# A change to a kernel

A Trainium2 kernel in raw Bass. Each change is traced through the code before it is run; then its result is given, and at the end why.

## The inputs

From the reference program:

~~~python
kernel_name = 'mk_decoder_postln_d2_seqx_r8_4f80f4'
~~~

The reference program's inputs, by name, type and shape:

~~~text
x: float32 [4, 256, 128]
ctx_1024: float32 [4, 256, 128]
L0_attn_w_in: float32 [128, 128]
L0_attn_w_x: float32 [128, 96]
L0_attn_w_dt: float32 [64, 128]
L0_attn_b_dt: float32 [128]
L0_attn_A_log: float32 [128, 16]
L0_attn_Dp: float32 [128]
L0_xattn_wq_w: float32 [128, 1024]
L0_xattn_wq_b: float32 [1024]
L0_xattn_wk_w: float32 [128, 1024]
L0_xattn_wk_b: float32 [1024]
L0_xattn_wv_w: float32 [128, 1024]
L0_xattn_wv_b: float32 [1024]
L0_xattn_mk: float32 [1, 128, 1024]
L0_xattn_mv: float32 [1, 128, 1024]
L0_xattn_wo_w: float32 [1024, 128]
L0_xattn_wo_b: float32 [128]
L0_ffn_in_proj_w: float32 [384, 128]
L0_ffn_in_proj_b: float32 [384]
L0_ffn_out_w: float32 [128, 128]
L0_ffn_out_b: float32 [128]
L0_ffn_ln1_g: float32 [128]
L0_ffn_ln1_b: float32 [128]
L0_ffn_router_w: float32 [8, 128]
L0_ffn_router_b: float32 [8]
L0_ffn_w1: float32 [8, 128, 128]
L0_ffn_b1: float32 [8, 128]
L0_ffn_w2: float32 [8, 128, 128]
L0_ffn_b2: float32 [8, 128]
L0_ffn_ln2_g: float32 [128]
L0_ffn_ln2_b: float32 [128]
L1_attn_gamma_in: float32 [128]
L1_attn_Wq: float32 [128, 1024]
L1_attn_Wk: float32 [128, 1024]
L1_attn_Wv: float32 [128, 1024]
L1_attn_gnn_w: float32 [2, 64, 64]
L1_attn_gnn_b: float32 [2, 64]
L1_attn_lin_w: float32 [64, 64]
L1_attn_lin_b: float32 [64]
L1_attn_Wo: float32 [1024, 128]
L1_attn_gamma_out: float32 [128]
L1_xattn_Wq: float32 [128, 128]
L1_xattn_bq: float32 [128]
L1_xattn_Wk: float32 [128, 128]
L1_xattn_bk: float32 [128]
L1_xattn_Wv: float32 [128, 128]
L1_xattn_bv: float32 [128]
L1_xattn_Wo: float32 [128, 128]
L1_xattn_bo: float32 [128]
L1_ffn_w1: float32 [512, 128]
L1_ffn_conv_w: float32 [512, 1, 3]
L1_ffn_conv_b: float32 [512]
L1_ffn_w2: float32 [128, 512]
~~~

## The kernel

This version passes the check below. Parts that the changes do not touch are left out, as marked.

~~~python
from contextlib import ExitStack
import concourse.bass as bass
from concourse import mybir
F32 = mybir.dt.float32
BF16 = mybir.dt.bfloat16
F16 = mybir.dt.float16
U32 = mybir.dt.uint32
ALU = mybir.AluOpType
ACT = mybir.ActivationFunctionType
AX = mybir.AxisListType
ds = bass.ds
P = 128
BATCH, SEQ, D = 4, 256, 128
TOK = BATCH * SEQ
TILES = TOK // P
BANK = 512
EPS = 1e-5
class Tally:
    def __init__(self, engine, sem, before=0):
        self.engine, self.sem, self.n, self.before = engine, sem, 0, before
    def add(self, instruction):
        instruction.then_inc(self.sem, 1)
        self.n += 1
    def settle(self):
        self.engine.wait_ge(self.sem, self.before + self.n)
    def step(self, instruction):
        self.add(instruction)
        self.settle()
class Resources:
    def __init__(self, nc, ctx, sems, tag):
        self.nc, self.ctx, self.sems, self.tag = nc, ctx, sems, tag
    def sb(self, name, shape, dt=F32):
        return self.ctx.enter_context(self.nc.sbuf_tensor(name, shape, dt))
    def sem(self, name):
        self.sems.append(self.nc.alloc_semaphore(name=f"{self.tag}_{name}"))
        return self.sems[-1]
class Weights:
# ... lines 38 to 40 left out
    def sb(self, name, shape):
        return self.ctx.enter_context(self.nc.sbuf_tensor(name, shape, F32))
    def load(self, sp):
        for dst, src in self.pairs:
# ... lines 45 to 55 left out
        self.x, self.xt = r.sb("x_rows", [P, TILES, D]), r.sb("x_cols", [P, TOK])
        self.ct = r.sb("ctx_cols", [P, TOK])
        self.ident, self.ones_row = r.sb("identity", [P, P]), r.sb("ones_row", [1, P])
        self.psum = ctx.enter_context(nc.psum_tensor("banks", [P, 8, BANK], F32))
def halves(ap):
    return ap.rearrange("p (h n) -> p h n", h=2)
def transpose_rows(nc, pe, src, src_ready, ident, banks, done):
    for t in range(TILES):
        if src_ready is not None:
            pe.wait_ge(src_ready[0], src_ready[1](t))
        ins = nc.tensor.transpose(banks[t // 4][:, (t % 4) * P:(t % 4 + 1) * P], src[:, t, :], ident)
        if t % 4 == 3:
            ins.then_inc(done, 1)
class NormBuffers:
    def __init__(self, r, tag):
        self.stats, self.mv = r.sb(f"{tag}_stats", [P, TILES, 6]), r.sb(f"{tag}_mean_var", [P, TILES, 2])
        self.ve, self.sd = r.sb(f"{tag}_var_eps", [P, TILES]), r.sb(f"{tag}_std", [P, TILES])
        self.rstd, self.shift = r.sb(f"{tag}_rstd", [P, TILES]), r.sb(f"{tag}_shift", [P, TILES])
        self.var_ready, self.sd_ready = r.sem(f"{tag}_var_ready"), r.sem(f"{tag}_sd_ready")
        self.scale_ready = r.sem(f"{tag}_scale_ready")
def norm_stats(nc, tally, b, rows):
    for t in range(TILES):
        tally.add(nc.vector.bn_stats(b.stats[:, t, :], rows[:, t, :]))
    tally.settle()
    for t in range(TILES):
        tally.add(nc.vector.bn_aggr(b.mv[:, t, :], b.stats[:, t, :]))
    tally.settle()
    nc.vector.tensor_scalar(b.ve[:], b.mv[:, :, 1], EPS, None, ALU.add).then_inc(b.var_ready, 1)
# ... lines 84 to 104 left out
DT_RANK, STATES = 64, 16
DT_MIN, DT_MAX = 0.001, 0.1
def selective_scan(nc, g, a):
    with ExitStack() as ctx:
        FIRST = 3
# ... lines 110 to 119 left out
        parts = r.sb("row_parts", [96, 1, TOK], BF16)
# ... lines 121 to 138 left out
        rsd = r.sb("ssm_rows", [P, TILES, D])
        nb = NormBuffers(r, "ssm_norm")
        loaded = {k: r.sem(f"loaded_{k}") for k in ("x", "ctx", "w", "small")}
        const_done, xt_psum, xt_ready, ct_psum, ct_ready = (r.sem(n) for n in (
            "const_done", "xt_psum", "xt_ready", "ct_psum", "ct_ready"))
# ... lines 144 to 152 left out
        dve_steps, act_steps, pool_steps, c_taken = (r.sem(n) for n in ("dve_steps", "act_steps", "pool_steps", "c_taken"))
        b_taken, skip_ready, inp_parts_last, soft_begun, dt_begun, inp_last_ready, half_summed = (r.sem(n) for n in (
            "b_taken", "skip_ready", "inp_parts_last", "soft_begun", "dt_begun", "inp_last_ready", "half_summed"))
        bank = [g.psum[:, i, :] for i in range(8)]
        pair = [g.psum[:, 2 * i:2 * i + 2, :] for i in range(4)]
        sums = bank[4:6]
        cols = lambda h: slice(h * BANK, (h + 1) * BANK)
# ... lines 160 to 414 left out
HEADS, DK, MEM = 16, 64, 128
PAIRS = HEADS // 2
KEYS = SEQ + MEM
KT = KEYS // P
QT = SEQ // P
VW = DK + 1
UNITS = 2 * BATCH
class MemoryWeights(Weights):
    def __init__(self, nc, ctx, a):
        super().__init__(nc, ctx, "xattn")
        self.w, self.wo = self.sb("xattn_w", [P, 3, HEADS * DK]), self.sb("wo", [P, PAIRS, D])
        self.bv, self.bo = self.sb("bv_all_rows", [P, HEADS * DK]), self.sb("bo_all_rows", [P, D])
        self.bqk = self.sb("bq_bk_cols", [P, 2, PAIRS])
        self.mk, self.mv = self.sb("mk_rows", [P, HEADS * DK]), self.sb("mv_rows", [P, HEADS, DK])
# ... lines 429 to 436 left out
        half = lambda name, shape: ctx.enter_context(nc.sbuf_tensor(name, shape, F16))
# ... lines 438 to 440 left out
        self.mk_hi, self.max_col = half("mk_cols_hi", [P, PAIRS, P]), [half(f"max_cols{i}", [P, P]) for i in range(2)]
        self.ident_h, self.ones, self.part_64 = (half(n, [P, P]) for n in ("identity_h", "xm_ones", "xm_64th"))
        self.high, self.wqk_lo_ready, self.wv_lo_ready, self.ct_lo_ready = (nc.alloc_semaphore(name=f"xattn_{n}") for n in (
            "high_parts", "wqk_lo_ready", "wv_lo_ready", "ct_lo_ready"))
        self.const_done, self.mk_psum, self.mk_hi_ready = (nc.alloc_semaphore(name=f"xattn_{n}") for n in (
# ... lines 446 to 473 left out
        w, w_hi, wo, bo, bv, mk, mv, bqk = given.w, given.w_hi, given.wo, given.bo, given.bv, given.mk, given.mv, given.bqk
        ct_hi, bv_parts = given.ct_hi, given.bv_parts
        w_lo, ct_lo, mk_hi, max_col = given.w_lo, given.ct_lo, given.mk_hi, given.max_col
        ident_h, ones, part_64 = given.ident_h, given.ones, given.part_64
# ... lines 478 to 490 left out
        rsum = [r.sb(f"x_inv_sums{i}", [P, 2]) for i in range(2)]
        on = [r.sb(f"out_normal{i}", [P, QT, HEADS, DK]) for i in range(2)]
        ont = [r.sb(f"out_cols{i}", [P, PAIRS, P]) for i in range(2)]
        rsd = r.sb("xattn_rows", [P, TILES, D])
        nb = NormBuffers(r, "xattn_norm")
        xt_psum, x_hi_ready, x_lo_ready, mk_lo_ready, x_biased = (r.sem(n) for n in (
            "xt_psum", "x_hi_ready", "x_lo_ready", "mk_lo_ready", "x_biased"))
        wqk_lo_ready, ct_lo_ready = given.wqk_lo_ready, given.ct_lo_ready
        bv_lo_ready, mv_hi_ready, mv_lo_ready, v_ones = (r.sem(n) for n in (
            "bv_lo_ready", "mv_hi_ready", "mv_lo_ready", "v_ones"))
        qk_psum, qk_hi_ready, qk_lo_ready, v_psum, v_hi_ready, v_lo_ready = (r.sem(n) for n in (
            "qk_psum", "qk_hi_ready", "qk_lo_ready", "v_psum", "v_hi_ready", "v_lo_ready"))
        rows_done, max_ready, max_turned, max_row_ready, scored, exp_ready, hi_ready, lo_ready = (r.sem(n) for n in (
            "rows_done", "max_ready", "max_turned", "max_row_ready", "scored", "exp_ready", "hi_ready", "lo_ready"))
        pv_done, rsum_ready, on_ready, on_turned, ont_ready, last_cols, y_psum, y_ready, steps_done = (r.sem(n) for n in (
            "pv_done", "rsum_ready", "on_ready", "on_turned", "ont_ready", "last_cols", "y_psum", "y_ready", "steps_done"))
        bank = [g.psum[:, i, :] for i in range(8)]
        row_banks, o_bank, qk_bank = g.psum[:, 0:2, :], bank[6], bank[7]
# ... lines 509 to 521 left out
        ring = [("x", 0), ("mk", 0)]
# ... lines 523 to 526 left out
        place = {what: s for s, what in enumerate(ring)}
        freed = {"x": (x_lo_ready, lambda i: 2), "mk": (mk_lo_ready, lambda i: 1), "unit": (hi_ready, lambda i: i + 1),
                 "v": (v_lo_ready, lambda i: i + 1), "turn": (ont_ready, lambda i: i + 1), "out": (y_ready, lambda i: i + 1)}
        banks_of = lambda what: g.psum[:, 2 + 2 * (place[what] % 2):4 + 2 * (place[what] % 2), :]
        flat = lambda z: z.rearrange("p h n -> p (h n)")
        block = ctx.enter_context(nc.Block())
        def wait_free(engine, what):
            s = place[what]
            if s >= 2:
                kind, i = ring[s - 2]
                engine.wait_ge(freed[kind][0], freed[kind][1](i))
# ... lines 538 to 549 left out
            def split_low(n):
                pool.wait_ge(hi_ready, n + 1)
                if n >= 3:
                    pool.wait_ge(pv_done, n - 2)
                nc.gpsimd.tensor_tensor(flat(e_lo[n % 3][:]), flat(e[n % 2][:]), flat(e_hi[n % 3][:]), ALU.subtract)\
                    .then_inc(lo_ready, 1)
# ... lines 556 to 665 left out
            def turn_out(t):
                wait_free(pe, ("turn", t))
                pe.wait_ge(on_ready, PAIRS * QT * (t // QT) + PAIRS * QT - QT + 1 + t % QT)
                for c in range(PAIRS):
                    ins = nc.tensor.transpose(banks_of(("turn", t))[:, c // 4, (c % 4) * P:(c % 4 + 1) * P],
                                              on[t // QT % 2][:, t % QT, 2 * c:2 * c + 2, :].rearrange("p h d -> p (h d)"),
                                              g.ident[:])
                    if c % 4 == 3:
                        ins.then_inc(on_turned, 1)
            def output(t):
                wait_free(pe, ("out", t))
                if t < LAST:
                    pe.wait_ge(ont_ready, t + 1)
                for c in range(PAIRS):
                    if t >= LAST and c % 4 == 0:
                        pe.wait_ge((ont_ready, last_cols)[c // 4], t + 1 if c == 0 else t - LAST + 1)
                    ins = nc.tensor.matmul(banks_of(("out", t))[:, 0, 0:D], ont[t % 2][:, c, :], wo[:, c, :],
                                           start=(c == 0), stop=(c == PAIRS - 1))
                ins.then_inc(y_psum, 1)
# ... lines 685 to 721 left out
            def exps(n):
                act.wait_ge(scored, n + 1)
                if n >= 2:
                    act.wait_ge(lo_ready, n - 1)
                if n >= 3:
                    act.wait_ge(pv_done, n - 2)
                nc.scalar.activation(e_hi[n % 3][:], banks_of(("unit", n))[:, :, 0:KEYS], ACT.Exp, scale=DK ** -0.5)
                nc.scalar.activation(e[n % 2][:], banks_of(("unit", n))[:, :, 0:KEYS], ACT.Exp, scale=DK ** -0.5)\
                    .then_inc(hi_ready, 1)
# ... lines 731 to 734 left out
            def copy_turned(t):
                act.wait_ge(on_turned, 2 * t + 2)
                if t >= 2:
                    act.wait_ge(y_psum, t - 1)
                nc.scalar.copy(ont[t % 2][:].rearrange("p (f c) m -> p f (c m)", f=2), banks_of(("turn", t)))\
                    .then_inc(ont_ready, 1)
# ... lines 741 to 775 left out
            def maxima(n):
                dve.wait_ge(rows_done, n + 1)
                if n >= 1:
                    dve.wait_ge(max_turned, n)
                nc.vector.tensor_reduce(max_col[n % 2][:].rearrange("p (h n) -> p h n", h=2)[:, :, 0],
                                        row_banks[:, :, 0:KEYS], AX.X, ALU.max, negate=True).then_inc(max_ready, 1)
# ... lines 782 to 799 left out
                nc.vector.tensor_copy(ont[t % 2][:, 4:8, :].rearrange("p c m -> p (c m)"), banks_of(("turn", t))[:, 1, :])\
# ... lines 801 to 807 left out
            def residual(t):
                dve.wait_ge(y_psum, t + 1)
                if t == 0:
                    dve.wait_ge(x_biased, 1)
                nc.vector.tensor_tensor(rsd[:, t, :], banks_of(("out", t))[:, 0, 0:D], g.x[:, t, :], ALU.add).then_inc(y_ready, 1)
                dve.wait_ge(y_ready, t + 1)
                steps.step(nc.vector.bn_stats(nb.stats[:, t, :], rsd[:, t, :]))
                steps.add(nc.vector.bn_aggr(nb.mv[:, t, :], nb.stats[:, t, :]))
# ... lines 816 to 848 left out
EXPERTS = 8
# ... lines 850 to 886 left out
        rsd = r.sb("ffn_rows", [P, TILES, D])
# ... lines 888 to 894 left out
        place = r.sb("best_places", [P, TILES, 8], U32)
# ... lines 896 to 902 left out
        nb = NormBuffers(r, "ffn_norm")
        x_biased, const_done, xt_psum, xt_ready, qkv_psum, qkv_ready = (r.sem(n) for n in (
            "x_biased", "const_done", "xt_psum", "xt_ready", "qkv_psum", "qkv_ready"))
        sub_ready, exp_ready, mixed_ready, mixed_psum, ont_ready, y_psum = (r.sem(n) for n in (
            "sub_ready", "exp_ready", "mixed_ready", "mixed_psum", "ont_ready", "y_psum"))
# ... lines 908 to 1155 left out
GHEADS, GK = 16, 64
GPAIRS = GHEADS // 2
# ... lines 1158 to 1183 left out
def graph_attention(nc, g, a):
    with ExitStack() as ctx:
# ... lines 1186 to 1189 left out
        GT = 2 * QT
        GU = 2 * GPAIRS
        HALF = GHEADS // 2
# ... lines 1193 to 1251 left out
        V_BANK = (6, 2, 3, 7, 4, 5, 6, 7)
# ... lines 1253 to 1331 left out
        def _(pe):
# ... lines 1333 to 1462 left out
            def propagate_feats(ch, t, i):
                b, s = t // 2, t % 2
                for half in range(2):
                    ring = i + half
                    fill_ring(ch, ring)
                    for hh in range(HALF):
                        head = HALF * half + hh
# ... lines 1470 to 1472 left out
            def chunk(ch):
# ... lines 1474 to 1490 left out
                def turn_out(k, t):
                    pe.wait_ge(on_ready, GU * ch + GPAIRS * (t // 2 + 1))
                    turn_wide(ch, k, on, t)
# ... lines 1494 to 1567 left out
        def _(act):
# ... lines 1569 to 1583 left out
            def values_high(ch, n):
                t, half = v_group(n)
                act.wait_ge(v_psum, 8 * ch + n + 1)
                nc.scalar.copy(v_hi[:, t, half_heads(half), 0:GK], heads(bank[V_BANK[n]])).then_inc(v_hi_ready, 1)
            def exps(n):
                act.wait_ge(max_ready, n + 1)
                if n >= 2:
                    act.wait_ge(turned, n - 1)
                    act.wait_ge(prod_ready, n - 1)
                for h in range(2):
                    for s, lo, hi in ((0, 0, 2 * P), (1, 2 * P, CK)):
                        ins = nc.scalar.activation(e[n % 2][:, h, lo:hi], bank[2 * (n % 2) + h][:, lo:hi], ACT.Exp,
                                                   bias=negmax[n % 2][:, s, h:h + 1])
                ins.then_inc(exp_ready, 1)
            def split_high(n):
                act.wait_ge(turned, n + 1)
                nc.scalar.copy(et_hi[:, n % GU], two_banks[2][:, :, 0:CK]).then_inc(et_hi_ready, 1)
            def copy_out(n):
                act.wait_ge(pv_done, n + 1)
                if n >= 3:
                    act.wait_ge(on_ready, n - 2)
                nc.scalar.copy(o_raw[n % 3][:].rearrange("p s h w -> p (s h w)"), bank[6][:, 0:4 * GW])\
                    .then_inc(o_ready, 1)
# ... lines 1607 to 1673 left out
        def _(dve):
# ... lines 1675 to 1693 left out
            def copy_values(ch, n):
                t, half = v_group(n)
# ... lines 1696 to 1698 left out
                nc.vector.tensor_copy(v[:, t, half_heads(half), :], heads(bank[V_BANK[n]])).then_inc(v_ready, 1)
            def maxima(n):
                dve.wait_ge(scored, n + 1)
                sb = two_banks[n % 2]
                nc.vector.tensor_reduce(negmax[n % 2][:, 0, :], sb[:, :, 0:2 * P], AX.X, ALU.max, negate=True)
                nc.vector.tensor_reduce(negmax[n % 2][:, 1, :], sb[:, :, 2 * P:CK], AX.X, ALU.max, negate=True)\
                    .then_inc(max_ready, 1)
            def split_low(n):
                dve.wait_ge(et_hi_ready, n + 1)
                nc.vector.tensor_tensor(et_lo[:, n % GU], two_banks[2][:, :, 0:CK], et_hi[:, n % GU], ALU.subtract)\
                    .then_inc(et_lo_ready, 1)
            def sum_diagonal(n):
                b, c = (n % GU) // GPAIRS, n % GPAIRS
                dve.wait_ge(prod_ready, n + 1)
                nc.vector.tensor_reduce(diag[:, 2 * b:2 * b + 2, 2 * c:2 * c + 2].rearrange("p s h -> p h s"),
                                        prod[n % 2][:], AX.X, ALU.add).then_inc(diag_ready, 1)
            def inverse_sums(n):
                b, c = (n % GU) // GPAIRS, n % GPAIRS
                dve.wait_ge(o_ready, n + 1)
                nc.vector.reciprocal(rsum[:, 2 * b:2 * b + 2, 2 * c:2 * c + 2], o_raw[n % 3][:, :, :, GK])\
                    .then_inc(rsum_ready, 1)
# ... lines 1720 to 1724 left out
            def take_feats(ch, t, i):
                for half in range(2):
                    ring, some = i + half, half_heads(half)
                    dve.wait_ge(filled, 24 * ch + ring + 1)
# ... lines 1729 to 1747 left out
            def chunk(ch):
# ... lines 1749 to 1767 left out
                dve.wait_ge(diag_ready, first + GU)
                dve.wait_ge(rsum_ready, first + GU)
# ... lines 1770 to 1813 left out
                nc.vector.tensor_tensor(y[:, GT * ch:GT * ch + GT, :], bank[7].rearrange("p (t c) -> p t c", c=D),
                                        const_rows[:].unsqueeze(1).broadcast_to([P, GT, D]), ALU.add)\
                    .then_inc(y_ready, 1)
# ... lines 1817 to 1822 left out
            dve.wait_ge(y_ready, 2)
            norm_stats(nc, ends, nb, y)
            norm_scale(nc, dve, ends, nb, 2)
            norm_apply(nc, ends, nb, y, xh)
            ends.step(nc.vector.tensor_tensor(xh[:], xh[:], gamma_out[:].unsqueeze(1).broadcast_to([P, TILES, D]),
                                              ALU.mult))
            ends.step(nc.vector.tensor_tensor(xh[:], xh[:], g.x[:], ALU.add))
            norm_stats(nc, ends, nb, xh)
            norm_scale(nc, dve, ends, nb, 3)
            norm_apply(nc, ends, nb, xh, g.x, VECTOR_TILES)
NHEADS, NK = 16, 8
NW = NK + 1
class NarrowWeights(Weights):
    def __init__(self, nc, ctx, a):
        super().__init__(nc, ctx, "narrow")
        self.w, self.bqk = self.sb("n_w", [P, 4, D]), self.sb("n_bqk", [P, 2])
        self.bv, self.bo = self.sb("n_bv", [P, D]), self.sb("n_bo", [P, D])
        self.pairs = [(self.w[:, j, :], a[f"L1_xattn_W{name}"]) for j, name in enumerate("qkvo")] + [
            (self.bqk[:, 0:1], a["L1_xattn_bq"]), (self.bqk[:, 1:2], a["L1_xattn_bk"]),
            (self.bv[:], every_row(a["L1_xattn_bv"])), (self.bo[:], every_row(a["L1_xattn_bo"])),
        ]
def narrow_attention(nc, g, a):
    with ExitStack() as ctx:
# ... lines 1846 to 2026 stand in the diff
            steps = Tally(dve, dve_steps)
# ... lines 2028 to 2094 stand in the diff
CHUNKS = HID // P
MAGIC = 1.5 * 2 ** 23
LEAST = 1e-5
class QuantisedWeights(Weights):
    def __init__(self, nc, ctx, a):
        super().__init__(nc, ctx, "qffn")
        self.w1, self.w2 = self.sb("w1_cols", [P, HID]), self.sb("w2_cols", [P, HID])
        self.taps, self.cb = self.sb("taps", [P, CHUNKS, 3]), self.sb("conv_bias", [P, CHUNKS])
        self.pairs = [
            (self.w1[:], a["L1_ffn_w1"]), (self.w2[:].rearrange("p (c n) -> p c n", c=CHUNKS), a["L1_ffn_w2"]),
            (self.taps[:], a["L1_ffn_conv_w"]), (self.cb[:], a["L1_ffn_conv_b"]),
        ]
def quantised_ffn(nc, g, a):
    with ExitStack() as ctx:
        r = Resources(nc, ctx, g.sems, "qffn")
        given = g.quantised
# ... lines 2111 to 2119 left out
        scale = r.sb("row_scale", [P, TILES])
        back = r.sb("row_back", [P, TILES])
        xq = r.sb("x_quant", [P, TILES, D])
        xqt = r.sb("x_quant_cols", [P, TOK])
        conv = [r.sb(f"conv{i}", [P, TOK]) for i in range(2)]
        act_cols = r.sb("silu_cols", [P, CHUNKS, TOK])
# ... lines 2126 to 2131 left out
        rsd = r.sb("f_rows", [P, TILES, D])
# ... lines 2133 to 2135 left out
        xt_psum, xt_ready, h_psum, mid_ready, conv_ready, silu_ready = (r.sem(n) for n in (
            "xt_psum", "xt_ready", "h_psum", "mid_ready", "conv_ready", "silu_ready"))
        g_psum, rounded_ready, hq_ready, hq_psum, hqt_ready, y_psum = (r.sem(n) for n in (
            "g_psum", "rounded_ready", "hq_ready", "hq_psum", "hqt_ready", "y_psum"))
        dve_steps, pool_steps = (r.sem(n) for n in (
            "dve_steps", "pool_steps"))
        bank = [g.psum[:, i, :] for i in range(8)]
        pair = [g.psum[:, 2 * i:2 * i + 2, :] for i in range(4)]
        block = ctx.enter_context(nc.Block())
        @block.gpsimd
        def _(pool):
# ... lines 2147 to 2149 left out
            nc.gpsimd.affine_select(out=ident_b[:], in_=ident_b[:], compare_op=ALU.not_equal, fill=1.0, base=0,
                                    pattern=[[-1, P]], channel_multiplier=1).then_inc(const_done, 1)
        @block.tensor
        def _(pe):
# ... lines 2154 to 2159 left out
            pe.wait_ge(xt_ready, 2)
# ... lines 2161 to 2176 left out
            for grp in range(2):
                pe.wait_ge(hq_ready, grp + 1)
                for t in range(4):
                    for c in range(CHUNKS):
                        dst = bank[2 * grp + t // 2].bitcast(BF16)[:, (t % 2) * HID + c * P:(t % 2) * HID + (c + 1) * P]
# ... lines 2182 to 2184 left out
            for t in range(TILES):
# ... lines 2186 to 2190 left out
                if t % 4 == 3:
                    ins.then_inc(y_psum, 1)
        @block.scalar
        def _(act):
            act.wait_ge(xt_psum, 1)
            nc.scalar.copy(xqt[:, 0:BANK], bank[4]).then_inc(xt_ready, 1)
            given.wait(act)
            for c in range(CHUNKS):
# ... lines 2199 to 2201 left out
                nc.scalar.activation(halves(conv[c % 2][:]), pair[c % 2], ACT.Identity, scale=taps[:, c, 1:2],
                                     bias=cb[:, c:c + 1]).then_inc(mid_ready, 1)
# ... lines 2204 to 2215 left out
        def _(dve):
# ... lines 2217 to 2257 left out
            for grp in range(2):
                cols = slice(4 * grp, 4 * grp + 4)
# ... lines 2260 to 2339 left out
~~~

## The check

Each version is built for the chip and then run in the instruction-level simulator with its race detector on. The run must end, and the outputs must be finite and agree with the reference within bounds. A version can fail by a data race, a semaphore race, a deadlock, NaN or inf, wrong values, a read of memory that it has not written, or a refusal by the build. The simulator fills memory that was never written with NaN and refuses most reads of bytes that still belong to an earlier tile. The race detector takes semaphore waits and drains, with what follows from them, as order. Queue order serves between TensorE's matmuls and transposes, except in the row-tile case below; on another engine it does not order a compute instruction's write after an earlier compute instruction's read, whatever the distance. It also counts as data races, when nothing orders them, two engines on one PSUM bank and 32-partition quadrant, reads included; two matmuls from different row tiles of one tiling mode into one bank and quadrant; and two Pool instructions in which different Q7 cores both read or both write the same 16 partitions, the cores being counted from each operand's start partition. A wait on an engine's compute instruction covers its earlier compute instructions. Most reads of SBUF or PSUM bytes last written under another tensor's name are refused, padding included.

## Change 1, to the kernel above

~~~diff
--- before.py
+++ after.py
@@ -1846,181 +1846,227 @@
         r = Resources(nc, ctx, g.sems, "narrow")
         given = g.narrow
         w, bqk, bv, bo = given.w, given.bqk, given.bv, given.bo
-        sel = r.sb("head_rows", [P, NHEADS])
-        q, k = r.sb("nq_cols", [P, TOK]), r.sb("nk_cols", [P, TOK])
-        q_parts = [r.sb(f"nq_part{i}", [P, TOK], F16) for i in range(2)]
-        k_parts = [r.sb(f"nk_part{i}", [P, TOK], F16) for i in range(2)]
-        qm = [[r.sb(f"nq_head{i}_part{j}", [P, TOK], F16) for j in range(2)] for i in range(2)]
-        v = r.sb("n_value_rows", [P, TILES, NHEADS, NK])
-        v_both = r.sb("n_values_parts", [P, TILES, NHEADS, 2, NW], F16)
-        v_flat = v_both[:].rearrange("p t h y w -> p (t h y w)")
-        v_parts = [v_both[:, :, :, y, :] for y in range(2)]
-        e = [r.sb(f"n_probs{i}", [P, QT, SEQ]) for i in range(2)]
-        et = [[r.sb(f"n_probs_cols{i}_part{j}", [P, QT, SEQ], F16) for j in range(2)] for i in range(2)]
-        negmax = [r.sb(f"n_negmax{i}", [P, QT]) for i in range(4)]
-        o_both = r.sb("n_out_raw", [P, TILES, NHEADS, 2, NW])
-        o_heads = o_both[:].rearrange("p t h y w -> p t (h y w)")
-        o = r.sb("n_out_sum", [P, TILES * NHEADS, NW])
-        rsum = r.sb("n_rsum", [P, TILES, NHEADS])
+        GROUPS, GH = NHEADS // 4, 4
+        QUADS, STEPS = BATCH * GROUPS, 2 * BATCH * GROUPS
+        TERMS = 3 * NK
+        saved = nc.dram_tensor("narrow_parts", [2, 2, 2, P, BANK], F16, kind="Internal").ap()
+        parts = [[r.sb(f"n{name}_parts{half}", [P, 2, BANK], F16) for half in range(2)] for name in "qk"]
+        op = [[r.sb(f"n{name}_terms{half}", [P, GROUPS, BANK], F16) for half in range(2)] for name in "qk"]
+        v = r.sb("n_values", [P, TILES * NHEADS * NW + 32])
+        v_heads = v[:, 0:TILES * NHEADS * NW].rearrange("p (t h w) -> p t h w", t=TILES, w=NW)
+        e = [r.sb(f"n_probs{i}", [P, 2, QT, SEQ]) for i in range(4)]
+        max_col = [r.sb(f"n_max_cols{i}", [P, 2, QT]) for i in range(2)]
+        diag = [r.sb(f"n_max_diag{i}", [P, 2, QT, P], F16) for i in range(3)]
+        ident_h, ones_h = r.sb("n_identity_h", [P, P], F16), r.sb("n_ones_h", [P, P], F16)
+        oc = [r.sb(f"n_out_turned{i}", [P, SEQ]) for i in range(2)]
+        rsum = [r.sb(f"n_rsum{i}", [P, QT, GH]) for i in range(2)]
         on = r.sb("n_out", [P, TILES, D])
         ont = r.sb("n_out_cols", [P, TILES, P])
         rsd = r.sb("n_rows", [P, TILES, D])
         nb = NormBuffers(r, "narrow_norm")
-        x_biased, sel_ready, xt_psum, xt_ready, q_psum, q_ready = (r.sem(n) for n in (
-            "x_biased", "sel_ready", "xt_psum", "xt_ready", "q_psum", "q_ready"))
-        k_ready, v_psum, v_ready, v_ones, qm_ready, scored = (r.sem(n) for n in (
-            "k_ready", "v_psum", "v_ready", "v_ones", "qm_ready", "scored"))
-        max_ready, exp_ready, turned, et_hi_ready, et_lo_ready, pv_done = (r.sem(n) for n in (
-            "max_ready", "exp_ready", "turned", "et_hi_ready", "et_lo_ready", "pv_done"))
-        o_ready, on_ready, on_turned, ont_ready, y_psum, dve_steps = (r.sem(n) for n in (
-            "o_ready", "on_ready", "on_turned", "ont_ready", "y_psum", "dve_steps"))
-        pool_steps, q_hi_ready, k_hi_ready, v_hi_ready, lo_ready = (r.sem(n) for n in (
-            "pool_steps", "q_hi_ready", "k_hi_ready", "v_hi_ready", "lo_ready"))
-        PARTS = ((0, 0), (1, 0), (0, 1))
+        x_biased, consts_ready, v_ones, xt_psum, xt_ready = (r.sem(n) for n in (
+            "x_biased", "consts_ready", "v_ones", "xt_psum", "xt_ready"))
+        q_psum, k_psum, v_psum, q_hi_ready, k_hi_ready, v_ready = (r.sem(n) for n in (
+            "q_psum", "k_psum", "v_psum", "q_hi_ready", "k_hi_ready", "v_ready"))
+        parts_ready = [r.sem(f"{name}_parts_ready") for name in "qk"]
+        parts_saved = [[r.sem(f"{name}_parts_saved{half}") for half in range(2)] for name in "qk"]
+        terms_ready = [r.sem(f"terms_ready{half}") for half in range(2)]
+        rows_done, max_ready, diag_ready, scored, exp_ready, pv_done = (r.sem(n) for n in (
+            "rows_done", "max_ready", "diag_ready", "scored", "exp_ready", "pv_done"))
+        oc_ready, oc_turned, rsum_ready, on_ready, on_turned, ont_ready = (r.sem(n) for n in (
+            "oc_ready", "oc_turned", "rsum_ready", "on_ready", "on_turned", "ont_ready"))
+        y_psum, y_ready, dve_steps = (r.sem(n) for n in ("y_psum", "y_ready", "dve_steps"))
         bank = [g.psum[:, i, :] for i in range(8)]
-        pair = [g.psum[:, 2 * i:2 * i + 2, :] for i in range(4)]
-        score_bank = [bank[0], bank[1], bank[4], bank[5]]
-        HUNITS = 2 * BATCH
+        rows_pair, q_pair, k_pair, v_pair = (g.psum[:, i:i + 2, :] for i in (0, 2, 4, 6))
+        score_pair = [q_pair, k_pair]
+        o_bank, turn_bank = bank[6], bank[7]
+        place = lambda n: (n // 2 // GROUPS, n // 2 % GROUPS, n % 2)
+        half_of = lambda b: b // 2
+        tokens = lambda b: slice(b % 2 * SEQ, b % 2 * SEQ + SEQ)
+        head_rows = lambda hp, h: slice(32 * (2 * hp + h), 32 * (2 * hp + h) + TERMS)
+        turn_after = {2 * GROUPS * b + 2 * GROUPS + 3: b for b in range(BATCH)}
+        output_after = {2 * GROUPS * b + 2 * GROUPS + 5: b for b in range(BATCH)}
+        END = max(output_after) + 1
+        ring = []
+        for n in range(END):
+            if n % 2 == 0 and 0 <= (n - 4) // 2 < QUADS:
+                ring.append(("quad", (n - 4) // 2))
+            if n in turn_after:
+                ring.append(("turn", turn_after[n]))
+            if n in output_after:
+                ring.append(("out", output_after[n]))
+        freed = {"quad": (on_ready, lambda i: i + 1), "turn": (ont_ready, lambda i: i + 1),
+                 "out": (y_ready, lambda i: QT * (i + 1))}
         block = ctx.enter_context(nc.Block())
+        def wait_free(engine, what):
+            at = ring.index(what)
+            if at >= 1:
+                kind, i = ring[at - 1]
+                engine.wait_ge(freed[kind][0], freed[kind][1](i))
         @block.sync
         def _(sp):
+            for half in range(2):
+                for j in range(2):
+                    sp.wait_ge(parts_ready[j], half + 1)
+                    sp.dma_start(saved[j, half].rearrange("y p n -> p y n"), parts[j][half][:])\
+                        .then_inc(parts_saved[j][half], 16)
+                for j in range(2):
+                    sp.wait_ge(parts_saved[j][half], 16)
+                    for t in range(3):
+                        y = int(t == 1 + j)
+                        for i in range(GH):
+                            sp.dma_start(op[j][half][32 * i + t * NK:32 * i + (t + 1) * NK, :, :],
+                                         saved[j, half, y].rearrange("(g i d) n -> i d g n", g=GROUPS, d=NK)[i])\
+                                .then_inc(terms_ready[half], 16)
             g.quantised.load(sp)
         @block.gpsimd
         def _(pool):
-            steps = Tally(pool, pool_steps)
-            nc.gpsimd.memset(v_parts[0][:, :, :, NK], 1.0).then_inc(v_ones, 1)
-            nc.gpsimd.memset(v_parts[1][:, :, :, NK], 0.0).then_inc(v_ones, 1)
-            steps.step(nc.gpsimd.memset(sel[:], 1.0))
-            steps.step(nc.gpsimd.affine_select(out=sel[:], in_=sel[:], compare_op=ALU.is_ge, fill=0.0, base=0,
-                                               pattern=[[-NK, NHEADS]], channel_multiplier=1))
-            nc.gpsimd.affine_select(out=sel[:], in_=sel[:], compare_op=ALU.is_ge, fill=0.0, base=NK - 1,
-                                    pattern=[[NK, NHEADS]], channel_multiplier=-1).then_inc(sel_ready, 1)
-            pool.wait_ge(v_hi_ready, 1)
-            nc.gpsimd.tensor_tensor(v_parts[1][:, :, :, 0:NK], v[:], v_parts[0][:, :, :, 0:NK], ALU.subtract)\
-                .then_inc(lo_ready, 1)
-            pool.wait_ge(lo_ready, 3)
-            pool.wait_ge(sel_ready, 1)
-            def mask_queries(head, i):
-                for part in range(2):
-                    nc.gpsimd.tensor_tensor(qm[i][part][:], q_parts[part][:],
-                                            sel[:, ds(head, 1)].broadcast_to([P, TOK]), ALU.mult).then_inc(qm_ready, 1)
-            mask_queries(0, 0)
-            mask_queries(1, 1)
+            nc.gpsimd.memset(v_heads[:, :, :, NK], 1.0).then_inc(v_ones, 1)
+            nc.gpsimd.memset(v[:, TILES * NHEADS * NW:], 0.0).then_inc(v_ones, 1)
+            nc.gpsimd.memset(ones_h[:], 1.0).then_inc(consts_ready, 1)
+            nc.gpsimd.tensor_copy(ident_h[:], g.ident[:]).then_inc(consts_ready, 1)
             given.wait(pool)
             pool.wait_ge(xt_psum, 2)
             add_bias(nc, g.x, bo).then_inc(x_biased, 1)
-            with pool.Fori(0, NHEADS // 2 - 1) as p:
-                for h in range(2):
-                    pool.wait_ge(scored, HUNITS * p + BATCH * (h + 1))
-                    mask_queries(2 * p + 2 + h, h)
+            pool.wait_ge(consts_ready, 2)
+            def spread_maxima(n):
+                pool.wait_ge(max_ready, n + 1)
+                if n >= 3:
+                    pool.wait_ge(scored, n - 2)
+                flat = lambda z: z.rearrange("p h q n -> p (h q) n")
+                nc.gpsimd.tensor_tensor(flat(diag[n % 3][:]), ident_h[:].unsqueeze(1).broadcast_to([P, 2 * QT, P]),
+                                        max_col[n % 2][:].rearrange("p h q -> p (h q)").unsqueeze(2)
+                                        .broadcast_to([P, 2 * QT, P]), ALU.mult).then_inc(diag_ready, 1)
+            for n in range(STEPS):
+                spread_maxima(n)
         @block.tensor
         def _(pe):
             transpose_rows(nc, pe, g.x, None, g.ident[:], bank[0:2], xt_psum)
             given.wait(pe)
-            for j in range(2):
-                nc.tensor.matmul(bank[4 + j], w[:, 1, :], g.ct[:, j * BANK:(j + 1) * BANK], start=True, stop=True)
+            for half in range(2):
+                cols = slice(half * BANK, (half + 1) * BANK)
+                pe.wait_ge(xt_ready, half + 1)
+                nc.tensor.matmul(q_pair[:, half, :], w[:, 0, :], g.xt[:, cols], start=True, stop=True).then_inc(q_psum, 1)
+                nc.tensor.matmul(k_pair[:, half, :], w[:, 1, :], g.ct[:, cols], start=True, stop=True).then_inc(k_psum, 1)
             for t in range(TILES):
-                ins = nc.tensor.matmul(bank[6 + t // 4][:, (t % 4) * D:(t % 4 + 1) * D], g.ct[:, t * P:(t + 1) * P],
+                ins = nc.tensor.matmul(v_pair[:, t // 4, (t % 4) * D:(t % 4 + 1) * D], g.ct[:, t * P:(t + 1) * P],
                                        w[:, 2, :], start=True, stop=True)
             ins.then_inc(v_psum, 1)
-            pe.wait_ge(xt_ready, 2)
-            for j in range(2):
-                ins = nc.tensor.matmul(bank[2 + j], w[:, 0, :], g.xt[:, j * BANK:(j + 1) * BANK], start=True, stop=True)
-            ins.then_inc(q_psum, 1)
-            pe.wait_ge(v_ready, 1)
-            pe.wait_ge(v_ones, 2)
-            pe.wait_ge(lo_ready, 3)
-            def scores(b, h, i):
+            def row_scores(n):
+                b, c, hp = place(n)
+                if n >= 1:
+                    pe.wait_ge(max_ready, n)
+                if n in (0, STEPS // 2):
+                    pe.wait_ge(terms_ready[half_of(b)], 16 * 2 * 3 * GH)
+                queries, keys, at = op[0][half_of(b)], op[1][half_of(b)], tokens(b)
                 for qt in range(QT):
-                    at = b * SEQ + qt * P
-                    for n, (x, y) in enumerate(PARTS):
-                        ins = nc.tensor.matmul(score_bank[i][:, qt * SEQ:(qt + 1) * SEQ], qm[h][x][:, at:at + P],
-                                               k_parts[y][:, b * SEQ:(b + 1) * SEQ], start=(n == 0), stop=(n == 2))
+                    for h in range(2):
+                        part = head_rows(hp, h)
+                        ins = nc.tensor.matmul(rows_pair[:, h, qt * SEQ:(qt + 1) * SEQ],
+                                               queries[part, c, at.start + qt * P:at.start + (qt + 1) * P],
+                                               keys[part, c, at], start=True, stop=True)
+                ins.then_inc(rows_done, 1)
+            def scores(n):
+                b, c, hp = place(n)
+                if n == 0:
+                    pe.wait_ge(parts_ready[0], 2)
+                if n == 1:
+                    pe.wait_ge(parts_ready[1], 2)
+                if n >= 2:
+                    pe.wait_ge(exp_ready, n - 1)
+                dst, at = score_pair[n % 2], tokens(b)
+                queries, keys = op[0][half_of(b)], op[1][half_of(b)]
+                for kt in range(2):
+                    for h in range(2):
+                        part = head_rows(hp, h)
+                        nc.tensor.matmul(dst[:, h, kt * SEQ:(kt + 1) * SEQ],
+                                         keys[part, c, at.start + kt * P:at.start + (kt + 1) * P], queries[part, c, at],
+                                         start=(kt == 0), stop=False, skip_group_check=True)
+                pe.wait_ge(diag_ready, n + 1)
+                for h in range(2):
+                    for kt in range(2):
+                        ins = nc.tensor.matmul(dst[:, h, kt * SEQ:(kt + 1) * SEQ], ones_h[:],
+                                               diag[n % 3][:, h, :, :].rearrange("p q n -> p (q n)"),
+                                               start=False, stop=True, skip_group_check=True)
                 ins.then_inc(scored, 1)
-            def turn(u, i):
-                pe.wait_ge(exp_ready, u + 1)
+            def values(u):
+                b, c = u // GROUPS, u % GROUPS
+                pe.wait_ge(exp_ready, 2 * u + 2)
+                if u == 0:
+                    pe.wait_ge(v_ready, 2)
+                    pe.wait_ge(v_ones, 2)
+                else:
+                    pe.wait_ge(oc_ready, u)
+                for kt in range(2):
+                    for j in range(GH):
+                        head = ((2 * b + kt) * NHEADS + GH * c + j) * NW
+                        ins = nc.tensor.matmul(o_bank[32 * j:32 * (j + 1), 0:SEQ], v[:, head:head + 32],
+                                               e[(2 * u + j // 2) % 4][:, j % 2, kt, :], start=(kt == 0), stop=(kt == 1))
+                ins.then_inc(pv_done, 1)
+            def turn_quad(u):
+                wait_free(pe, ("quad", u))
+                if u == 0:
+                    pe.wait_ge(v_ready, 2)
+                pe.wait_ge(oc_ready, u + 1)
                 for qt in range(QT):
-                    for kt in range(2):
-                        ins = nc.tensor.transpose(bank[2 + i][:, (2 * qt + kt) * P:(2 * qt + kt + 1) * P],
-                                                  e[i][:, qt, kt * P:(kt + 1) * P], g.ident[:])
-                ins.then_inc(turned, 1)
-            def values(u, p, b, h, i):
-                pe.wait_ge(et_lo_ready, u + 1)
-                for qt in range(QT):
-                    for kt in range(2):
-                        head = ds(((QT * b + kt) * NHEADS + h) * 2 * NW + p * (4 * NW), 2 * NW)
-                        for x in range(2):
-                            ins = nc.tensor.matmul(bank[6 + i][:, qt * 2 * NW:(qt + 1) * 2 * NW],
-                                                   et[i][x][:, qt, kt * P:(kt + 1) * P], v_flat[:, head],
-                                                   start=(kt == 0 and x == 0), stop=(kt == 1 and x == 1))
-                ins.then_inc(pv_done, 1)
-            def pair_steps(p, first, more):
-                for j in range(HUNITS):
-                    u, n = HUNITS * p + j, (j + 1) % HUNITS
-                    h, b = n // BATCH, n % BATCH
-                    if j + 1 < HUNITS or more:
-                        if b == 0:
-                            pe.wait_ge(qm_ready, 4 * (p if n else p + 1) + 2 * h + 2)
-                        scores(b, h, n % 4)
-                    if not (first and j < 1):
-                        turn(u - 1, (j - 1) % 2)
-                    if not (first and j < 2):
-                        jj = (j - 2) % HUNITS
-                        values(u - 2, p if j >= 2 else p - 1, jj % BATCH, jj // BATCH, j % 2)
-            pe.wait_ge(qm_ready, 2)
-            scores(0, 0, 0)
-            pair_steps(0, True, True)
-            with pe.Fori(1, NHEADS // 2 - 1) as p:
-                pair_steps(p, False, True)
-            pair_steps(NHEADS // 2 - 1, False, False)
-            last = NHEADS // 2 * HUNITS
-            turn(last - 1, 1)
-            values(last - 2, NHEADS // 2 - 1, BATCH - 2, 1, 0)
-            values(last - 1, NHEADS // 2 - 1, BATCH - 1, 1, 1)
-            pe.wait_ge(on_ready, 1)
-            transpose_rows(nc, pe, on, None, g.ident[:], bank[2:4], on_turned)
-            pe.wait_ge(ont_ready, 2)
-            for t in range(TILES):
-                y = bank[t // 4][:, (t % 4) * D:(t % 4 + 1) * D]
-                ins = nc.tensor.matmul(y, ont[:, t, :], w[:, 3, :], start=True, stop=True)
-            ins.then_inc(y_psum, 1)
+                    ins = nc.tensor.transpose(turn_bank[:, qt * P:(qt + 1) * P], oc[u % 2][:, qt * P:(qt + 1) * P], g.ident[:])
+                ins.then_inc(oc_turned, 1)
+            def turn_out(b):
+                wait_free(pe, ("turn", b))
+                pe.wait_ge(on_ready, GROUPS * (b + 1))
+                for i in range(QT):
+                    ins = nc.tensor.transpose(turn_bank[:, i * P:(i + 1) * P], on[:, QT * b + i, :], g.ident[:])
+                ins.then_inc(on_turned, 1)
+            def output(b):
+                wait_free(pe, ("out", b))
+                pe.wait_ge(ont_ready, b + 1)
+                for i in range(QT):
+                    ins = nc.tensor.matmul(turn_bank[:, i * D:(i + 1) * D], ont[:, QT * b + i, :], w[:, 3, :],
+                                           start=True, stop=True)
+                ins.then_inc(y_psum, 1)
+            row_scores(0)
+            row_scores(1)
+            for n in range(END):
+                if n + 2 < STEPS:
+                    row_scores(n + 2)
+                if n < STEPS:
+                    scores(n)
+                if n % 2 == 1 and 0 <= (n - 3) // 2 < QUADS:
+                    values((n - 3) // 2)
+                if n % 2 == 0 and 0 <= (n - 4) // 2 < QUADS:
+                    turn_quad((n - 4) // 2)
+                if n in turn_after:
+                    turn_out(turn_after[n])
+                if n in output_after:
+                    output(output_after[n])
         @block.scalar
         def _(act):
             act.wait_ge(xt_psum, 1)
             nc.scalar.copy(g.xt[:, 0:BANK], bank[0]).then_inc(xt_ready, 1)
             given.wait(act)
-            act.wait_ge(v_psum, 1)
-            nc.scalar.activation(halves(k[:]), pair[2], ACT.Identity, bias=bqk[:, 1:2]).then_inc(k_ready, 1)
-            nc.scalar.activation(halves(k_parts[0][:]), pair[2], ACT.Identity, bias=bqk[:, 1:2]).then_inc(k_hi_ready, 1)
-            act.wait_ge(v_ready, 1)
-            nc.scalar.copy(v_parts[0][:, :, :, 0:NK], v[:]).then_inc(v_hi_ready, 1)
-            act.wait_ge(q_ready, 1)
-            nc.scalar.copy(q_parts[0][:], q[:]).then_inc(q_hi_ready, 1)
-            def exps(u, i, k, first):
-                act.wait_ge(max_ready, u + 1)
-                if not first:
-                    act.wait_ge(turned, u - 1)
-                for qt in range(QT):
-                    ins = nc.scalar.activation(e[i][:, qt, :], score_bank[k][:, qt * SEQ:(qt + 1) * SEQ], ACT.Exp,
-                                               bias=negmax[k][:, qt:qt + 1])
-                ins.then_inc(exp_ready, 1)
-            def split_high(u, i, first):
-                act.wait_ge(turned, u + 1)
-                if not first:
-                    act.wait_ge(pv_done, u - 1)
-                nc.scalar.copy(et[i][0][:].rearrange("p q n -> p (q n)"), bank[2 + i]).then_inc(et_hi_ready, 1)
-            def pair_steps(p, first):
-                for j in range(HUNITS):
-                    u = HUNITS * p + j
-                    exps(u, j % 2, j % 4, first and j < 2)
-                    if not (first and j < 1):
-                        split_high(u - 1, (j - 1) % 2, first and j < 3)
-            pair_steps(0, True)
-            with act.Fori(1, NHEADS // 2) as p:
-                pair_steps(p, False)
-            split_high(NHEADS // 2 * HUNITS - 1, 1, False)
-            act.wait_ge(on_turned, 1)
-            nc.scalar.copy(ont[:, 0:4, :].rearrange("p t c -> p (t c)"), bank[2]).then_inc(ont_ready, 1)
+            for half in range(2):
+                act.wait_ge(q_psum, half + 1)
+                nc.scalar.activation(parts[0][half][:, 0, :], q_pair[:, half, :], ACT.Identity, bias=bqk[:, 0:1])\
+                    .then_inc(q_hi_ready, 1)
+                act.wait_ge(k_psum, half + 1)
+                nc.scalar.activation(parts[1][half][:, 0, :], k_pair[:, half, :], ACT.Identity, bias=bqk[:, 1:2])\
+                    .then_inc(k_hi_ready, 1)
+            def exps(n):
+                act.wait_ge(scored, n + 1)
+                if n >= 4:
+                    act.wait_ge(pv_done, (n - 4) // 2 + 1)
+                nc.scalar.activation(e[n % 4][:].rearrange("p h k n -> p h (k n)"), score_pair[n % 2], ACT.Exp,
+                                     scale=NK ** -0.5).then_inc(exp_ready, 1)
+            def copy_quad(u):
+                act.wait_ge(pv_done, u + 1)
+                if u >= 2:
+                    act.wait_ge(oc_turned, u - 1)
+                nc.scalar.copy(oc[u % 2][:], o_bank[:, 0:SEQ]).then_inc(oc_ready, 1)
+            for n in range(2 * QUADS + 3):
+                if n < STEPS:
+                    exps(n)
+                if n % 2 == 1 and n >= 3:
+                    copy_quad((n - 3) // 2)
             norm_finish(nc, act, nb, 1, rsd, g.x)
         @block.vector
         def _(dve):
@@ -2028,67 +2074,64 @@
             dve.wait_ge(xt_psum, 2)
             nc.vector.tensor_copy(g.xt[:, BANK:], bank[1]).then_inc(xt_ready, 1)
             given.wait(dve)
+            for half in range(2):
+                dve.wait_ge(q_hi_ready, half + 1)
+                nc.vector.scalar_tensor_tensor(parts[0][half][:, 1, :], q_pair[:, half, :], bqk[:, 0:1],
+                                               parts[0][half][:, 0, :], ALU.add, ALU.subtract).then_inc(parts_ready[0], 1)
+                dve.wait_ge(k_hi_ready, half + 1)
+                nc.vector.scalar_tensor_tensor(parts[1][half][:, 1, :], k_pair[:, half, :], bqk[:, 1:2],
+                                               parts[1][half][:, 0, :], ALU.add, ALU.subtract).then_inc(parts_ready[1], 1)
             dve.wait_ge(v_psum, 1)
-            for t in range(TILES):
-                ins = nc.vector.tensor_tensor(v[:, t].rearrange("p h d -> p (h d)"),
-                                              bank[6 + t // 4][:, (t % 4) * D:(t % 4 + 1) * D], bv[:], ALU.add)
-            ins.then_inc(v_ready, 1)
-            dve.wait_ge(q_psum, 1)
-            nc.vector.tensor_scalar(halves(q[:]), pair[1], bqk[:, 0:1], NK ** -0.5, ALU.add, ALU.mult)\
-                .then_inc(q_ready, 1)
-            dve.wait_ge(k_ready, 1)
-            dve.wait_ge(k_hi_ready, 1)
-            nc.vector.tensor_tensor(k_parts[1][:], k[:], k_parts[0][:], ALU.subtract).then_inc(lo_ready, 1)
-            dve.wait_ge(q_ready, 1)
-            dve.wait_ge(q_hi_ready, 1)
-            nc.vector.tensor_tensor(q_parts[1][:], q[:], q_parts[0][:], ALU.subtract).then_inc(lo_ready, 1)
-            def maxima(u, i):
-                dve.wait_ge(scored, u + 1)
-                nc.vector.tensor_reduce(negmax[i][:], score_bank[i].rearrange("p (q n) -> p q n", q=QT), AX.X, ALU.max,
+            for half in range(2):
+                nc.vector.tensor_tensor(v_heads[:, 4 * half:4 * half + 4, :, 0:NK],
+                                        v_pair[:, half, :].rearrange("p (t h d) -> p t h d", t=4, d=NK),
+                                        bv[:].rearrange("p (h d) -> p h d", d=NK).unsqueeze(1)
+                                        .broadcast_to([P, 4, NHEADS, NK]), ALU.add).then_inc(v_ready, 1)
+            def maxima(n):
+                dve.wait_ge(rows_done, n + 1)
+                if n >= 2:
+                    dve.wait_ge(diag_ready, n - 1)
+                nc.vector.tensor_reduce(max_col[n % 2][:], rows_pair.rearrange("p h (q n) -> p h q n", q=QT), AX.X, ALU.max,
                                         negate=True).then_inc(max_ready, 1)
-            def split_low(u, i):
-                dve.wait_ge(et_hi_ready, u + 1)
-                nc.vector.tensor_tensor(et[i][1][:].rearrange("p q n -> p (q n)"), bank[2 + i],
-                                        et[i][0][:].rearrange("p q n -> p (q n)"), ALU.subtract)\
-                    .then_inc(et_lo_ready, 1)
-            def copy_out(u, p, b, h, i):
-                dve.wait_ge(pv_done, u + 1)
-                nc.vector.tensor_copy(o_heads[:, QT * b:QT * b + QT, ds(h * 2 * NW + p * (4 * NW), 2 * NW)],
-                                      bank[6 + i][:, 0:QT * 2 * NW].rearrange("p (q w) -> p q w", q=QT))\
-                    .then_inc(o_ready, 1)
-            def pair_steps(p, first, more):
-                for j in range(HUNITS):
-                    u, n = HUNITS * p + j, (j + 1) % HUNITS
-                    if j + 1 < HUNITS or more:
-                        maxima(u + 1, n % 4)
-                    if not (first and j < 1):
-                        split_low(u - 1, (j - 1) % 2)
-                    if not (first and j < 2):
-                        jj = (j - 2) % HUNITS
-                        copy_out(u - 2, p if j >= 2 else p - 1, jj % BATCH, jj // BATCH, j % 2)
-            maxima(0, 0)
-            pair_steps(0, True, True)
-            with dve.Fori(1, NHEADS // 2 - 1) as p:
-                pair_steps(p, False, True)
-            pair_steps(NHEADS // 2 - 1, False, False)
-            last = NHEADS // 2 * HUNITS
-            split_low(last - 1, 1)
-            copy_out(last - 2, NHEADS // 2 - 1, BATCH - 2, 1, 0)
-            copy_out(last - 1, NHEADS // 2 - 1, BATCH - 1, 1, 1)
-            dve.wait_ge(o_ready, last)
-            both = o_both[:].rearrange("p t h y w -> p (t h) y w")
-            steps.step(nc.vector.tensor_tensor(o[:], both[:, :, 0, :], both[:, :, 1, :], ALU.add))
-            steps.step(nc.vector.reciprocal(rsum[:].rearrange("p t h -> p (t h)"), o[:, :, NK]))
-            nc.vector.tensor_tensor(on[:].rearrange("p t (h d) -> p (t h) d", d=NK), o[:, :, 0:NK],
-                                    rsum[:].rearrange("p t h -> p (t h)").unsqueeze(2)
-                                    .broadcast_to([P, TILES * NHEADS, NK]), ALU.mult).then_inc(on_ready, 1)
-            dve.wait_ge(on_turned, 2)
-            nc.vector.tensor_copy(ont[:, 4:8, :].rearrange("p t c -> p (t c)"), bank[3]).then_inc(ont_ready, 1)
-            dve.wait_ge(y_psum, 1)
-            dve.wait_ge(x_biased, 1)
-            eights = lambda z: z.rearrange("p (h t) c -> p h (t c)", h=2)
-            steps.step(nc.vector.tensor_tensor(eights(rsd[:]), eights(g.x[:]), pair[0], ALU.add))
-            norm_stats(nc, steps, nb, rsd)
+            def normalise(u):
+                b, c = u // GROUPS, u % GROUPS
+                dve.wait_ge(oc_turned, u + 1)
+                o = turn_bank[:, 0:QT * P].rearrange("p (q j w) -> p q j w", q=QT, j=GH)
+                nc.vector.reciprocal(rsum[u % 2][:], o[:, :, :, NK]).then_inc(rsum_ready, 1)
+                dve.wait_ge(rsum_ready, u + 1)
+                nc.vector.tensor_tensor(on[:, QT * b:QT * b + QT, c * 32:(c + 1) * 32].rearrange("p q (j d) -> p q j d", j=GH),
+                                        o[:, :, :, 0:NK], rsum[u % 2][:].unsqueeze(3).broadcast_to([P, QT, GH, NK]),
+                                        ALU.mult).then_inc(on_ready, 1)
+            def copy_turned(b):
+                dve.wait_ge(on_turned, b + 1)
+                nc.vector.tensor_copy(ont[:, QT * b:QT * b + QT, :].rearrange("p t n -> p (t n)"), turn_bank[:, 0:QT * P])\
+                    .then_inc(ont_ready, 1)
+            def residual(b):
+                dve.wait_ge(y_psum, b + 1)
+                if b == 0:
+                    dve.wait_ge(x_biased, 1)
+                for t in range(QT * b, QT * b + QT):
+                    nc.vector.tensor_tensor(rsd[:, t, :], turn_bank[:, t % QT * D:(t % QT + 1) * D], g.x[:, t, :], ALU.add)\
+                        .then_inc(y_ready, 1)
+                for t in range(QT * b, QT * b + QT):
+                    dve.wait_ge(y_ready, t + 1)
+                    steps.add(nc.vector.bn_stats(nb.stats[:, t, :], rsd[:, t, :]))
+                steps.settle()
+                for t in range(QT * b, QT * b + QT):
+                    steps.add(nc.vector.bn_aggr(nb.mv[:, t, :], nb.stats[:, t, :]))
+            maxima(0)
+            maxima(1)
+            for n in range(END):
+                if n + 2 < STEPS:
+                    maxima(n + 2)
+                if n % 2 == 0 and 0 <= (n - 4) // 2 < QUADS:
+                    normalise((n - 4) // 2)
+                if n in turn_after:
+                    copy_turned(turn_after[n])
+                if n in output_after:
+                    residual(output_after[n])
+            steps.settle()
+            nc.vector.tensor_scalar(nb.ve[:], nb.mv[:, :, 1], EPS, None, ALU.add).then_inc(nb.var_ready, 1)
             norm_scale(nc, dve, steps, nb, 1)
             norm_apply(nc, steps, nb, rsd, g.x, VECTOR_TILES)
 HID = 512
~~~

### Trace

1. Hunks.
 - Declarations: masked heads `qm`, `et`, `v_both` and `o_both` go. `saved` (DRAM), `parts`, `op`, a padded `v`, four `e`, `max_col`, `diag`, `oc` and new semaphores come. Banks 0-1 become `rows_pair`, 2-3 `q_pair`, 4-5 `k_pair`, 6-7 `v_pair`, later `o_bank` and `turn_bank`.
 - Sync: stores `parts`, reloads them as 24 term rows per head, then loads the quantised weights.
 - Pool: memsets, a half-precision identity, `add_bias`, `spread_maxima`.
 - TensorE: projections by half, waiting `xt_ready` at `half + 1`; then `row_scores`, `scores`, `values`, turns, output.
 - ScalarE: first `xt` half, high parts, `exps`, `copy_quad`.
 - VectorE: second `xt` half, low parts, values, `maxima`, `normalise`, `residual`, norm.

2. Term layout. `"(g i d) n -> i d g n"` with g=4, d=8 gives i=4, and `[i]` has shape [8, 4, 512]. The destination rows `32 * i + t * NK` to +8 match. With `y = int(t == 1 + j)`, queries hold hi, lo, hi and keys hi, hi, lo, so the sum is hi·hi + lo·hi + hi·lo. Row 32i of group g is head 4g+i, which agrees with `GH * c + j` in `values` and column `c * 32` in `normalise`. Rows 24-31 of each strip are unwritten, but `head_rows` stops at 24.

3. DMA counts. `parts_saved[j][half]` gets one DMA, and the wait is 16. `terms_ready[half]` gets 2·3·4 = 24 DMAs, or 384, and the wait `16 * 2 * 3 * GH` is 384, the full total. The Trainium skill's DMA page warns that intermediate counts prove nothing when DMAs share a semaphore; none is used here. The store of half 0 waits `parts_ready[j]` at 1, set by VectorE after it waited on the ScalarE high part, so both planes are ordered.

4. Projection inputs: which increment meets the first wait? TensorE does `pe.wait_ge(xt_ready, half + 1)`, then reads `g.xt[:, cols]`. For half=0 the value is 1 and the columns are 0-511. The writers are:
 - ScalarE: `act.wait_ge(xt_psum, 1)`, then `copy(g.xt[:, 0:BANK], bank[0]).then_inc(xt_ready, 1)`.
 - VectorE: `dve.wait_ge(xt_psum, 2)`, then `tensor_copy(g.xt[:, BANK:], bank[1]).then_inc(xt_ready, 1)`.
 The two copies raise the same semaphore from different engines. VectorE waits only on TensorE's second transpose group, never on ScalarE. If ScalarE is slow, VectorE's increment takes `xt_ready` from 0 to 1, and TensorE then reads columns 0-511 while ScalarE may still be writing them.

5. Does anything else close step 4? Between the transposes and this wait TensorE has only `given.wait(pe)`, which concerns weights. ScalarE reaches its copy first in its printed stream, and VectorE's printed stream has no wait on ScalarE before its own copy. The removed code waited for 2 before reading either half, so it needed both increments; the new first wait accepts either. At half=1 the value is 2 and both are in. So only the first wait is ambiguous. It stays open: different, mutually unordered increments can meet it. The likely timing (ScalarE starts after the fourth transpose, VectorE after the eighth) would keep values right, but that is not an order.

6. Row scores. At n=0 banks 0-1 are rewritten after `terms_ready[0]`, which follows both `xt` copies through the parts. Within a step, h=0 writes bank 0 from row strip 64hp and h=1 writes bank 1 from 64hp+32, so different row tiles use different banks. Between steps `max_ready` at n means `maxima(n - 1)` has read the banks and so the earlier matmuls are done. At n=16 `terms_ready[1]` is waited. At n=31 the wait is 31.

7. Scores. kt=0 has start true and clears the bits of the whole bank; kt=1 writes columns 256-511 with clear bits and overwrites; the `ones_h` products then add. Each bank gets one 32-row tile, then 128-row matmuls, a different tiling mode. At n=0 `parts_ready[0]` at 2 frees banks 2-3; at n=1 `parts_ready[1]` frees 4-5; at n=2 `exp_ready` at 1 covers `exps(0)`. The diagonal's fp16 rounding shifts every key of one query alike and cancels in the division.

8. Ring buffers. `max_col[n % 2]` is rewritten after `diag_ready` n-1, hence after `spread_maxima(n - 2)`. `diag[n % 3]` waits `scored` n-2, hence after `scores(n - 3)`. `e[n % 4]` at n=4 waits `pv_done` 1, the unit that read slots 0 and 1. All three hold.

9. Values. The last head starts at 127·9 = 1143 and ends at 1175, inside 1184. Pool writes the ones and padding, VectorE the rest, and u=0 waits `v_ready` 2 and `v_ones` 2. Outputs start at partitions 0, 32, 64 and 96, four quadrants each cleared by its own first matmul; the extra rows are finite.

10. Turn bank and liveness. `turn_quad` runs at n=4, 6, ..., 34; `turn_out` at 11, 19, 27, 35; `output` at 13, 21, 29, 37; END is 38. `wait_free` waits for the previous ring user's reader, and VectorE runs the same order. `copy_quad(15)` falls at n=33, inside ScalarE's range of 35. `maxima(n + 2)` precedes `normalise` on VectorE, so the next `row_scores` is not starved. No cycle appears.

11. Tail. `rsum_ready` guards the reciprocal, `y_ready` guards `bn_stats`, and `steps.settle()` precedes the variance add. The `given.wait` definition is left out and decides nothing above.

12. Weighing. The only open place is step 4: `xt_ready` at 1 can be satisfied by ScalarE or VectorE. The detector should report it as a semaphore race; the unordered read of `g.xt` is its data-race face and the second possibility. It is met at the first projection, before attention begins. The forecast is a semaphore race.

Verdict before the run: it fails with a semaphore race (chance of passing: 8 in 100).

### Result

The version failed with a semaphore race.

~~~text
SemaphoreRace: DVE (I-12750) increments semaphore 170:narrow_xt_ready from 1 to 2 and is not ordered after PE (I-11839)'s wait for it >= 1, which can be met by Activation (I-12593) (incremented it to 1) and also by this update: on hardware the wait may pass after either.
~~~

## Trying a fix

Step 4 found it: DVE's I-12750 is the `g.xt[:, BANK:]` copy, Activation's I-12593 the first-half copy, PE's I-11839 the `half + 1` wait at 1. Making VectorE wait for ScalarE's increment orders the two and keeps the early first projection; raising the wait to 2 would lose it.

~~~diff
--- before.py
+++ after.py
@@ -2073,4 +2073,5 @@
             steps = Tally(dve, dve_steps)
             dve.wait_ge(xt_psum, 2)
+            dve.wait_ge(xt_ready, 1)
             nc.vector.tensor_copy(g.xt[:, BANK:], bank[1]).then_inc(xt_ready, 1)
             given.wait(dve)
~~~

With VectorE's increment ordered after ScalarE's, the wait at 1 means that columns 0-511 are written, and the wait at 2 means both halves. An uncounted increment ordered after the counted one is safe. No cycle arises: ScalarE's copy needs only `xt_psum` at 1. No count or space changes. What remains is a later fault that the early stop hid; the printed ring, bank and `rsum` waits recount cleanly, so a pass is likely. Chance of passing: 87 in 100.

The patched version passed the check.

The pass confirms that VectorE's wait for `xt_ready` at 1 removes the semaphore race in the simulator; the patched version was not run on a chip. The patch cures the fault but adds more order than needed: VectorE's copy of `bank[1]` can no longer overlap ScalarE's copy of `bank[0]`. The early first projection stays. A semaphore for each half would keep both.

## Why change 1 failed

The rule behind the message: a wait for a count must not be satisfiable by either of two increments when the uncounted one is ordered neither after the wait nor after the counted one. Before the change, `pe.wait_ge(xt_ready, 2)` stood in front of the query projection, the only one that reads `g.xt`, and needed both copies.

A chip could be harmed: the Trainium skill's overview page says that the engines run in parallel and synchronise only through semaphores. If VectorE came first, TensorE could read columns 0-511 of `g.xt` before ScalarE had written them. No run shows wrong values from this.

The trace in hindsight. The trace's forecast was right. Steps 4 and 5 decided it, and both hold. That the message names only the wait for 1 is consistent with step 5, which called the wait at half=1 unambiguous. In the patched version the simulator found no fault in the row tiles, PSUM banks, slot reuse and liveness that steps 6 to 10 go through. The body of `given.wait` is left out; step 5's remark that it concerns weights rests on its name.

To carry over. When a semaphore raised by two engines is waited for at a partial count, check that each increment which the wait does not count is ordered after the wait or after the increments that it counts; if one is not, order it so or give each part its own semaphore.
